# A change to a kernel

A Trainium2 kernel in Tile for eight cores. Each change is traced through the code before it is run; then its result is given, and at the end why.

## The inputs

From the reference program:

~~~python
kernel_name = 'mk_vit_tower_d1_tok_img768_r4_a41bc5'
~~~

The reference program's inputs, by name, type and shape, before any split over the cores:

~~~text
x: bfloat16 [16, 3, 96, 96]
L0_tok_conv_w: bfloat16 [192, 3, 16, 16]
L0_tok_conv_b: bfloat16 [192]
L0_tok_pos_table: bfloat16 [1024, 192]
L0_attn_w_in: bfloat16 [576, 192]
L0_attn_w_out: bfloat16 [192, 192]
L0_ffn_Wg: bfloat16 [128, 192]
L0_ffn_e_bias: bfloat16 [128]
L0_ffn_W_gate_up: bfloat16 [128, 192, 928]
L0_ffn_W_down: bfloat16 [128, 464, 192]
L0_ffn_Wsg: bfloat16 [192, 928]
L0_ffn_Wsu: bfloat16 [192, 928]
L0_ffn_Wsd: bfloat16 [928, 192]
~~~

## The kernel

This version passes the check below. Parts that the changes do not touch are left out, as marked.

~~~python
import contextlib
import numpy as np
import ml_dtypes
import concourse.bass as bass
from concourse import mybir
F32 = mybir.dt.float32
BF = mybir.dt.bfloat16
HF = mybir.dt.float16
I16 = mybir.dt.int16
I32 = mybir.dt.int32
ALU = mybir.AluOpType
ACT = mybir.ActivationFunctionType
AX = mybir.AxisListType
ALL8 = ("core_a", "core_b", "hbm")
NT = 6
CH = 96
T = 72
TP = 80
def input_shard_spec():
    return {"x": (ALL8, None, None, None)}
def _consts():
    bf = ml_dtypes.bfloat16
# ... lines 23 to 37 left out
    cb[81, 488:560] = 1.0
    jt = np.zeros((8, 128, NT), np.float32)
    for p in range(8):
        jt[p] = (p + 1 + 8 * np.arange(NT))[None, :]
    return ca.astype(bf), cb.astype(bf), jt
def kernel(tc, ins, outs):
# ... lines 44 to 48 left out
    V, S, P, G, Q = nc.vector, nc.scalar, nc.tensor, nc.gpsimd, nc.sync
    with contextlib.ExitStack() as es:
        sb = es.enter_context(tc.sbuf_pool(name="sb", bufs=1))
        ev1 = sb.tile([1, 8, 4], F32, name="ev1")
        ev2 = sb.tile([1, 8], F32, name="ev2")
        ev3 = sb.tile([1, 8, 8], F32, name="ev3")
        ev4 = sb.tile([1, 8], F32, name="ev4")
        ev5 = sb.tile([1, 8], F32, name="ev5")
        ev6 = sb.tile([96, 8, 12], F32, name="ev6")
        ev7 = sb.tile([96, 8, 4], F32, name="ev7")
        x2all = sb.tile([128, 5, 192], BF, name="x2all")
        wpall = sb.tile([128, 8, 82], BF, name="wpall")
        wwall = sb.tile([128, 8, 80], BF, name="wwall")
        rcv = sb.tile([TP, 8, 192], BF, name="rcv")
        fin = sb.tile([36, 8, 2, 192], BF, name="fin")
        x = ins["x"]
        ptab = ins["L0_tok_pos_table"]
        wgu_d, wd_d = ins["L0_ffn_W_gate_up"], ins["L0_ffn_W_down"]
        xs = sb.tile([96, 12, 96], BF, name="xs")
        def load_x(eng, b, c, sft):
            eng.dma_start(out=xs[32 * c + sft:32 * c + 32:2, 6 * b:6 * b + 6, 0:96 - 8 * sft],
                          in_=x[b, c].rearrange("(f k) w -> k f w", k=16)[:, :, 8 * sft:96])
        posA = sb.tile([82, 192], BF, name="posA")
        posB = sb.tile([81, 192], BF, name="posB")
        def load_pos(eng, k):
            src = ptab[k * 512:k * 512 + 480, :].rearrange("(l r) c -> l r c", r=160)[:, 0:27, :]
            eng.dma_start(out=(posB if k else posA)[0:81, :], in_=src)
        man = tc.manual_schedule(engines={mybir.EngineType.PE, mybir.EngineType.Activation, mybir.EngineType.DVE, mybir.EngineType.Pool})
        man.__enter__()
        dum = sb.tile([1, 4], F32, name="dum")
        V.memset(dum[:], 0.0)
        wz = sb.tile([128, 512], BF, name="wz")
        V.memset(wz[:], 0.0)
        cw = sb.tile([96, 2, 768], BF, name="cw")
        ca = sb.tile([128, 128], BF, name="ca")
        cb = sb.tile([128, 632], BF, name="cb")
        win = sb.tile([96, 6, 192], BF, name="win")
        wout = sb.tile([96, 2, 192], BF, name="wout")
        Q.dma_start(out=cw[:], in_=ins["L0_tok_conv_w"].rearrange("(t p) c k q -> p t (c k q)", p=96))
        S.dma_start(out=ca[:], in_=ca_d[:, :])
        load_x(G, 0, 0, 0)
        load_x(S, 0, 1, 0)
        S.activation(out=dum[0:1, 2:3], in_=dum[0:1, 3:4], func=ACT.Sqrt)
        Q.dma_start(out=win[:], in_=ins["L0_attn_w_in"].rearrange("(p t) c -> p t c", t=6))
        load_x(G, 0, 0, 1)
        load_x(Q, 0, 1, 1)
        load_x(G, 0, 2, 0)
        load_x(Q, 1, 1, 0)
        load_x(G, 0, 2, 1)
        load_x(Q, 1, 1, 1)
        load_x(G, 1, 0, 0)
        load_x(Q, 1, 2, 0)
        load_x(G, 1, 0, 1)
        load_x(G, 1, 2, 1)
        Q.dma_start(out=cb[:], in_=cb_d[:, :])
        load_pos(G, 0)
        load_pos(Q, 1)
        Q.dma_start(out=posA[81:82, :], in_=ins["L0_tok_conv_b"].rearrange("(o c) -> o c", o=1))
        Q.dma_start(out=wout[:], in_=ins["L0_attn_w_out"].rearrange("(p t) c -> p t c", t=2))
        wg = sb.tile([128, 192], BF, name="wg")
        Q.dma_start(out=wg[:], in_=ins["L0_ffn_Wg"][:, :])
        ebias = sb.tile([T, 128], BF, name="ebias")
        Q.dma_start(out=ebias[:], in_=ins["L0_ffn_e_bias"].rearrange("(o c) -> o c", o=1).broadcast_to([T, 128]))
        jcol = sb.tile([128, NT], F32, name="jcol")
        pid = Q.partition_id()
        Q.dma_start(out=jcol[:], in_=jt_d[bass.ds(pid, 1)].rearrange("o p j -> (o p) j"))
        wsg = sb.tile([96, 2, 928], BF, name="wsg")
        Q.dma_start(out=wsg[:], in_=ins["L0_ffn_Wsg"].rearrange("(k p) f -> p k f", k=2))
        wsu = sb.tile([96, 2, 928], BF, name="wsu")
        Q.dma_start(out=wsu[:], in_=ins["L0_ffn_Wsu"].rearrange("(k p) f -> p k f", k=2))
        wsd = sb.tile([116, 4, 384], BF, name="wsd")
        Q.dma_start(out=wsd[:], in_=ins["L0_ffn_Wsd"].rearrange("(a p b) f -> p a (b f)", a=4, b=2))
        cc = es.enter_context(tc.collective(
            replica_groups=[list(range(8))],
            shared_outs=[ev1[:], ev2[:], ev3[:], ev4[:], ev5[:], ev6[:], ev7[:], x2all[:], wpall[:], wwall[:], rcv[:], fin[:]], sems=12))
        sems = list(cc.sems)
        def xchg(k, out, in_, **kw):
            inc = cc.remote_dma_broadcast_einops(out, in_, remote_sem=sems[k], **kw)
            return lambda: cc.wait_inc(sems[k], inc, acquire=[out])
        idb = ca[:]
        tri = cb[:, 0:128]
        oneb = cb[:, 128:256]
        rind = cb[0:8, 256:384]
        slot = cb[:, 384:480]
        iotae = cb[:, 480:481]
        oha = cb[0:82, 488:560]
        ohb = cb[0:81, 560:632]
        onef = sb.tile([1, 128], F32, name="onef")
        V.memset(onef[:], 1.0 / 127.0)
        o127 = sb.tile([1, 128], F32, name="o127")
        V.memset(o127[:], 127.0)
        n1024 = sb.tile([128, 1], F32, name="n1024")
        V.memset(n1024[:], -1024.0)
        thr2 = sb.tile([128, 2], F32, name="thr2")
        V.memset(thr2[:, 0:1], 0.5)
        V.memset(thr2[:, 1:2], 96.5)
        eps5 = sb.tile([128, 1], F32, name="eps5")
        V.memset(eps5[:], 1e-5)
        vpad = sb.tile([96, 2, 2, 128], BF, name="vpad")
        V.memset(vpad[:], 0.0)
        apad = sb.tile([108, 4, 2, 64], BF, name="apad")
        V.memset(apad[:], 0.0)
        VM = sb.tile([128, 4, 384], BF, name="VM")
        V.memset(VM[:], 0.0)
        st1 = sb.tile([128, 4], F32, name="st1")
        V.memset(st1[:], 1e-8)
        st3 = sb.tile([128, 8], F32, name="st3")
        V.memset(st3[:], 3.0e38)
        x2b = sb.tile([TP, 192], BF, name="x2b")
        V.memset(x2b[:], 0.0)
        wp_ = sb.tile([128, 82], BF, name="wp_")
        V.memset(wp_[:], -1024.0)
        ww_ = sb.tile([128, 80], BF, name="ww_")
        V.memset(ww_[:], 0.0)
        oneT = sb.tile([128, T], F32, name="oneT")
        V.memset(oneT[:], 1.0)
        chs = sb.tile([T, 130], F32, name="chs")
        V.memset(chs[:], 3.0e38)
        idft = sb.tile([128, 128], F32, name="idft")
        G.tensor_copy(out=idft[:], in_=ca[:])
        idf = idft[:]
        hmt = sb.tile([96, 6], F32, name="hmt")
        G.tensor_copy(out=hmt[:], in_=cb[0:96, 481:487])
        with tc.psum_pool(name="psA", bufs=1) as ps:
            def ptile(shape, dt=F32, tag="tp", bufs=3):
                return ps.tile(shape, dt, tag=tag, bufs=bufs, name=tag)
            wps = ptile([128, 512], F32, "ht", 1)
            def heat(n, cols=256):
                for _ in range(n):
                    P.matmul(wps[:, 0:cols], lhsT=wz[:, 0:128], rhs=wz[:, 0:cols], start=True, stop=True)
            heat(7, 512)
            def colred(st, n, op, name):
                tp = ptile([n, 128], F32, "st", 2)
                P.transpose(tp[:], st, idf)
                r = sb.tile([n, 1], F32, name=name)
                V.tensor_reduce(out=r[:], in_=tp[:], op=op, axis=AX.X)
                return r
            def bcred(row, mul, f, op, name, n=8):
                o = ptile([128, n * f], F32, "st", 2)
                P.matmul(o[:], lhsT=mul[:], rhs=row, start=True, stop=True)
                g = sb.tile([128, f], F32, name=name)
                V.tensor_reduce(out=g[:], in_=o[:].rearrange("p (r f) -> p f r", r=n), op=op, axis=AX.X)
                return g
            def recip(a, n, name):
                r = sb.tile([128, n], F32, name=name)
                V.reciprocal(out=r[:], in_=a)
                return r
            cwp = sb.tile([96, 8, 2, 96], BF, name="cwp")
            cwv = cw[:].rearrange("p t (r m) -> p m t r", m=8)
            V.tensor_copy(out=cwp[:, 0:4], in_=cwv[:, 0:4])
            V.tensor_copy(out=cwp[:, 4:8], in_=cwv[:, 4:8])
            sw = sb.tile([128, 2], F32, name="sw")
            isw = sb.tile([128, 2], F32, name="isw")
            def wmax(i):
                tpw = ptile([1, 96], F32, "st", 2)
                P.transpose(tpw[:], wmx[:, i:i + 1], idf[0:96, 0:96])
                wm = sb.tile([1, 1], F32, name=f"wm{i}")
                V.tensor_reduce(out=wm[:], in_=tpw[:], op=ALU.max, axis=AX.X)
                return wm
            def wscale(i, wm):
                wb = ptile([128, 1], F32, "st", 2)
                P.matmul(wb[:], lhsT=onef[:], rhs=wm[:], start=True, stop=True)
                V.tensor_scalar(out=sw[:, i:i + 1], in0=wb[:], scalar1=1e-8 / 127.0, scalar2=None, op0=ALU.max)
                V.reciprocal(out=isw[:, i:i + 1], in_=sw[:, i:i + 1])
            wmx = sb.tile([96, 2], F32, name="wmx")
            V.tensor_reduce(out=wmx[:, 0:1], in_=win[:].rearrange("p a b -> p (a b)"), op=ALU.max, axis=AX.X, apply_absolute_value=True)
            cT = sb.tile([96, 8, 192], BF, name="cT")
            for g4 in range(2):
                tp = ptile([96, 4, 192], BF)
                for kk in range(4):
                    for t in range(2):
                        P.transpose(tp[:, kk, t * 96:t * 96 + 96], cwp[:, g4 * 4 + kk, t], idb[0:96, 0:96])
                (V.tensor_copy if g4 % 2 else S.copy)(out=cT[:, g4 * 4:g4 * 4 + 4, :], in_=tp[:])
            wraw = []
            for c in range(2):
                tp = ptile([96, 6, 96], BF)
                for t in range(6):
                    P.transpose(tp[:, t, :], win[:, t, c * 96:c * 96 + 96], idb[0:96, 0:96])
                wr = sb.tile([96, 576], BF, name=f"wraw{c}")
                S.copy(out=wr[:].rearrange("k (p t) -> k t p", t=6), in_=tp[:])
# ... lines 229 to 236 left out
            for k in range(8):
                P.matmul(hps[:], lhsT=xsf[:, k::16], rhs=cT[:, k, :], start=(k == 0), stop=False)
            P.matmul(hps[:], lhsT=ohb, rhs=posB[:], start=False, stop=False)
            P.matmul(hps[:], lhsT=oha, rhs=posA[:], start=False, stop=True)
            wq = [sb.tile([96, 576], I16, name=f"wq{c}") for c in range(2)]
            wT = [sb.tile([96, 576], HF, name=f"wT{c}") for c in range(2)]
            V.tensor_scalar(out=wq[0][:], in0=wraw[0][:], scalar1=isw[0:96, 0:1], scalar2=None, op0=ALU.mult)
            S.activation(out=wq[1][:], in_=wraw[1][:], func=ACT.Copy, scale=isw[0:96, 0:1])
            V.tensor_copy(out=wT[0][:], in_=wq[0][:])
            V.tensor_scalar(out=st1[96:128, 0:3], in0=isw[96:128, 0:1].to_broadcast([32, 3]), scalar1=1e-8, scalar2=None, op0=ALU.mult)
            h0 = sb.tile([T, 192], F32, name="h0")
            st_ln = sb.tile([T, 6], F32, name="st_ln")
            mv_ln = sb.tile([T, 2], F32, name="mv_ln")
            V.bn_stats(out=st_ln[:], in_=hps[:])
            V.bn_aggr(out=mv_ln[:], in_=st_ln[:])
            sd_ln = sb.tile([T, 1], F32, name="sd_ln")
            S.activation(out=sd_ln[:], in_=mv_ln[:, 1:2], func=ACT.Sqrt, bias=eps5[0:T, :])
            xT = sb.tile([96, 2, T], F32, name="xT")
            xh = sb.tile([96, 2, T], HF, name="xh")
            xo = sb.tile([96, 2, T], HF, name="xo")
            heat(10)
            V.tensor_copy(out=wT[1][:], in_=wq[1][:])
            rs_ln = sb.tile([T, 1], F32, name="rs_ln")
            V.reciprocal(out=rs_ln[:], in_=sd_ln[:])
            xl = sb.tile([T, 192], F32, name="xl")
# ... lines 262 to 271 left out
            woq = sb.tile([96, 2, 2, 96], I16, name="woq")
            woT = sb.tile([96, 2, 192], BF, name="woT")
# ... lines 274 to 283 left out
            for c in range(2):
                for t in range(2):
                    P.transpose(tpo[:, c, t, :], wout[:, t, c * 96:c * 96 + 96], idb[0:96, 0:96])
            S.activation(out=dum[0:1, 2:3], in_=sd_ln[0:1, 0:1], func=ACT.Exp, scale=0.0)
            wgT = sb.tile([96, 2, 128], F32, name="wgT")
            for i, dst in enumerate((qkq, qkk, qkv)):
# ... lines 290 to 294 left out
            w4 = sb.tile([128, 1], F32, name="w4")
# ... lines 296 to 302 left out
            tqs = [sb.tile([96, 2, T], I16, name=f"tq{i}") for i in range(3)]
            qm = sb.tile([96, 2, 2, 6, 36], BF, name="qm")
            tq0 = tqs[0][:].rearrange("p c (i n) -> p c i n", i=2)
            ki = sb.tile([96, 2, T], BF, name="ki")
            S.activation(out=tqs[1][:], in_=qkk[:], func=ACT.Copy, scale=f1[0:96, 1:2])
            V.tensor_scalar(out=tqs[0][:], in0=qkq[:], scalar1=f1[0:96, 0:1], scalar2=None, op0=ALU.mult)
            for h in range(3):
                V.tensor_scalar(out=qm[:, :, :, h, :], in0=tq0, scalar1=hmt[:, h:h + 1], scalar2=None, op0=ALU.mult)
            V.tensor_copy(out=ki[:], in_=tqs[1][:])
            S.activation(out=qm[:, :, :, 5, :], in_=tq0, func=ACT.Copy, scale=hmt[:, 5:6])
            for h in (3, 4):
                V.tensor_scalar(out=qm[:, :, :, h, :], in0=tq0, scalar1=hmt[:, h:h + 1], scalar2=None, op0=ALU.mult)
            S.activation(out=tqs[2][:], in_=qkv[:], func=ACT.Copy, scale=f1[0:96, 2:3])
            st2 = sb.tile([128, 1], F32, name="st2")
            V.tensor_scalar(out=st2[:], in0=f1[:, 0:1], scalar1=f1[:, 1:2], scalar2=r4[:], op0=ALU.mult, op1=ALU.mult)
# ... lines 318 to 330 left out
            rowm = sb.tile([108, 8], F32, name="rowm")
            V.tensor_reduce(out=rowm[:], in_=sp[:], op=ALU.max, axis=AX.X)
            sqk = sb.tile([128, 1], F32, name="sqk")
# ... lines 334 to 336 left out
            for c in range(2):
                for i in range(2):
                    P.matmul(vt[:, c * 2 + i, :], lhsT=vpad[:, c, i, :], rhs=idb[0:96, 0:96], start=True, stop=True)
            S.copy(out=VM[0:36, :, 0:336].rearrange("p b (i s) -> p b i s", s=112)[:, :, :, 0:16],
                   in_=vt[0:36, :, 0:48].rearrange("p b (i d) -> p b i d", d=16))
# ... lines 342 to 348 left out
            ss = sb.tile([128, 1], F32, name="ss")
            S1 = sb.tile([108, 8, 36], I16, name="S1")
            Ex = sb.tile([108, 8, 36], F32, name="Ex")
            rmx = sb.tile([108, 8], I16, name="rmx")
            H = [slice(0, 4), slice(4, 8)]
            V.tensor_scalar(out=rmx[:], in0=rowm[:], scalar1=f2[0:108, :], scalar2=None, op0=ALU.mult)
            V.tensor_scalar(out=S1[:, H[0]], in0=sp[:, H[0]], scalar1=f2[0:108, :], scalar2=None, op0=ALU.mult)
            V.tensor_scalar(out=ss[:], in0=g2[:], scalar1=sqk[:], scalar2=None, op0=ALU.mult)
            V.tensor_tensor(out=S1[:, H[0]], in0=S1[:, H[0]], in1=rmx[:, H[0]].unsqueeze(2).to_broadcast([108, 4, 36]), op=ALU.subtract)
            S.activation(out=Ex[:, H[0]], in_=S1[:, H[0]], func=ACT.Exp, scale=ss[0:108, :])
            V.tensor_scalar(out=S1[:, H[1]], in0=sp[:, H[1]], scalar1=f2[0:108, :], scalar2=None, op0=ALU.mult)
            V.tensor_tensor(out=S1[:, H[1]], in0=S1[:, H[1]], in1=rmx[:, H[1]].unsqueeze(2).to_broadcast([108, 4, 36]), op=ALU.subtract)
            S.activation(out=Ex[:, H[1]], in_=S1[:, H[1]], func=ACT.Exp, scale=ss[0:108, :])
            heat(16)
            for hf in H:
# ... lines 364 to 368 left out
            rs = sb.tile([108, 8], F32, name="rs")
            V.reciprocal(out=rs[:], in_=st3[0:108, :])
            V.tensor_tensor(out=Ex[:], in0=Ex[:], in1=rs[:].unsqueeze(2).to_broadcast([108, 8, 36]), op=ALU.mult)
            wscale(1, wm1)
            s1v = sb.tile([128, 1], F32, name="s1v")
# ... lines 374 to 380 left out
            aT = sb.tile([128, 4, 108], BF, name="aT")
            st4 = sb.tile([128, 1], F32, name="st4")
            heat(5)
            for q2 in range(2):
                V.tensor_scalar(out=apad[:, 2 * q2:2 * q2 + 2, :, 0:36], in0=Ex[:, 4 * q2:4 * q2 + 4].rearrange("p (b t) k -> p b t k", t=2),
                                scalar1=f3[0:108, :], scalar2=128.0, op0=ALU.mult, op1=ALU.add)
                for b in (2 * q2, 2 * q2 + 1):
                    P.transpose(tp[:, b, :], apad[:, b].rearrange("p t k -> p (t k)"), idb[0:108, 0:108])
            V.tensor_scalar(out=st4[:], in0=f3[:], scalar1=rv8[:], scalar2=None, op0=ALU.mult)
            V.tensor_scalar(out=aT[:], in0=tp[:], scalar1=-128.0, scalar2=None, op0=ALU.add)
# ... lines 391 to 404 left out
            sav = sb.tile([128, 1], F32, name="sav")
# ... lines 406 to 412 left out
            ct = sb.tile([96, 2, T], I16, name="ct")
            V.tensor_scalar(out=ct[:], in0=cp[:], scalar1=f4[0:96, :], scalar2=None, op0=ALU.mult)
            ci = sb.tile([96, 2, T], BF, name="ci")
            V.tensor_copy(out=ci[:], in_=ct[:])
            st5 = sb.tile([128, 1], F32, name="st5")
            V.tensor_scalar(out=st5[:], in0=f4[:], scalar1=rav[:], scalar2=None, op0=ALU.mult)
            S.activation(out=dum[0:1, 0:1], in_=f4[0:1, :], func=ACT.Sqrt)
            heat(9)
            yp = ptile([96, 2, T], F32, "mm", 2)
# ... lines 422 to 428 left out
            sco = sb.tile([128, 1], F32, name="sco")
            V.tensor_scalar(out=sco[:], in0=g4[:], scalar1=sav[:], scalar2=None, op0=ALU.mult)
            xq = sb.tile([96, 2, T], F32, name="xq")
            xqh = sb.tile([96, 2, T], I16, name="xqh")
            V.tensor_scalar(out=xqh[:], in0=xT[:], scalar1=f1[0:96, 3:4], scalar2=None, op0=ALU.mult)
            V.tensor_scalar(out=xq[:], in0=xqh[:], scalar1=g1[0:96, 3:4], scalar2=None, op0=ALU.mult)
            wgm = sb.tile([128, 6], F32, name="wgm")
            V.bn_stats(out=wgm[:], in_=wg[:])
            wgv = sb.tile([128, 2], F32, name="wgv")
            V.bn_aggr(out=wgv[:], in_=wgm[:])
            wgc = sb.tile([128, 192], F32, name="wgc")
# ... lines 440 to 444 left out
            sy = sb.tile([128, 1], F32, name="sy")
            r = sb.tile([96, 2, T], F32, name="r")
            yq = sb.tile([96, 2, T], I16, name="yq")
# ... lines 448 to 455 left out
            st6 = sb.tile([96, 12], F32, name="st6")
# ... lines 457 to 459 left out
            st7 = sb.tile([96, 4], F32, name="st7")
# ... lines 461 to 464 left out
            mv = sb.tile([96, 2, 2], F32, name="mv")
            for c in range(2):
                V.bn_aggr(out=mv[:, c, :], in_=ev6[:, :, 6 * c:6 * c + 6])
            rs6 = sb.tile([96, 2], F32, name="rs6")
            sd6 = sb.tile([96, 2], F32, name="sd6")
            S.activation(out=sd6[:], in_=mv[:, :, 1], func=ACT.Sqrt, bias=eps5[0:96, :])
            w7()
            gx = sb.tile([96, 2], F32, name="gx")
            V.tensor_reduce(out=gx[:], in_=ev7[:, :, 0:2].rearrange("p r f -> p f r"), op=ALU.max, axis=AX.X)
            gn = sb.tile([96, 2], F32, name="gn")
# ... lines 475 to 477 left out
            V.tensor_tensor(out=gx[:], in0=gx[:], in1=gn[:], op=ALU.max)
            V.reciprocal(out=rs6[:], in_=sd6[:])
            gs = sb.tile([96, 2], F32, name="gs")
            V.tensor_tensor(out=gs[:], in0=gx[:], in1=rs6[:], op=ALU.mult)
            heat(24)
            tp7 = ptile([1, 2, 96], F32, "st", 2)
            for c in range(2):
                P.transpose(tp7[:, c, :], gs[:, c:c + 1], idf[0:96, 0:96])
            rn = sb.tile([96, 2, T], F32, name="rn")
            V.tensor_scalar(out=rn[:, 0], in0=r[:, 0], scalar1=mv[:, 0, 0:1], scalar2=rs6[:, 0:1], op0=ALU.subtract, op1=ALU.mult)
            m7 = sb.tile([1, 1], F32, name="m7")
            V.tensor_reduce(out=m7[:], in_=tp7[:].rearrange("o c p -> o (c p)"), op=ALU.max, axis=AX.X)
            heat(3)
            b7 = ptile([128, 1], F32, "st", 2)
            P.matmul(b7[:], lhsT=onef[:], rhs=m7[:], start=True, stop=True)
            V.tensor_scalar(out=rn[:, 1], in0=r[:, 1], scalar1=mv[:, 1, 0:1], scalar2=rs6[:, 1:2], op0=ALU.subtract, op1=ALU.mult)
            heat(8)
            s7 = sb.tile([128, 1], F32, name="s7")
            V.tensor_scalar(out=s7[:], in0=b7[:], scalar1=1e-8 / 127.0, scalar2=None, op0=ALU.max)
            f7 = recip(s7[:], 1, "f7")
            rnh = sb.tile([96, 2, T], I16, name="rnh")
            V.tensor_scalar(out=rnh[:], in0=rn[:], scalar1=f7[0:96, :], scalar2=None, op0=ALU.mult)
            rq = sb.tile([96, 2, T], BF, name="rq")
            V.tensor_copy(out=rq[:], in_=rnh[:])
            hp = ptile([T, 192], F32, "mm", 2)
            for c in range(2):
                P.matmul(hp[:, 96 * c:96 * c + 96], lhsT=rq[:, c, :], rhs=idb[0:96, 0:96], start=True, stop=True)
            h1 = sb.tile([T, 192], F32, name="h1")
            V.scalar_tensor_tensor(out=h1[:], in0=hp[:], scalar=s7[0:T, :], in1=h0[:], op0=ALU.mult, op1=ALU.add)
            heat(3)
            tph = ptile([96, 2, T], F32)
            for k in range(2):
                P.transpose(tph[:, k, :], h1[:, 96 * k:96 * k + 96], idf[0:T, 0:T])
            st_l2 = sb.tile([T, 6], F32, name="st_l2")
            V.bn_stats(out=st_l2[:], in_=h1[:])
            mv_l2 = sb.tile([T, 2], F32, name="mv_l2")
            V.bn_aggr(out=mv_l2[:], in_=st_l2[:])
            sd_l2 = sb.tile([T, 1], F32, name="sd_l2")
            S.activation(out=sd_l2[:], in_=mv_l2[:, 1:2], func=ACT.Sqrt, bias=eps5[0:T, :])
            S.activation(out=dum[0:1, 0:1], in_=sd_l2[0:1, :], func=ACT.Sigmoid)
            h1T = sb.tile([96, 2, T], F32, name="h1T")
            V.tensor_copy(out=h1T[:], in_=tph[:])
            rs_l2 = sb.tile([T, 1], F32, name="rs_l2")
            V.reciprocal(out=rs_l2[:], in_=sd_l2[:])
            heat(5)
            lp = ptile([T, 128], F32, "mm", 2)
            for k in range(2):
                P.matmul(lp[:], lhsT=h1T[:, k, :], rhs=wgT[:, k, :], start=(k == 0), stop=(k == 1))
            V.tensor_scalar(out=x2b[0:T, :], in0=h1[:], scalar1=mv_l2[:, 0:1], scalar2=rs_l2[:], op0=ALU.subtract, op1=ALU.mult)
            heat(3)
            wx2 = xchg(6, x2all[:], x2b[:], repeat="R (t q) c -> S (R q) t c", sizes={"q": 16})
            tp = ptile([96, 2, T], BF)
            for k in range(2):
                P.transpose(tp[:, k, :], x2b[0:T, 96 * k:96 * k + 96], idb[0:T, 0:T])
            sig = sb.tile([T, 128], F32, name="sig")
            S.activation(out=sig[:], in_=lp[:], func=ACT.Sigmoid, scale=rs_l2[:])
            x2Tb = sb.tile([96, 2, T], BF, name="x2Tb")
            S.copy(out=x2Tb[:], in_=tp[:])
            heat(8)
            sint = sb.tile([116, 8, T], BF, name="sint")
            sgp, sup = [None, None], [None, None]
            def sh_gu(hf):
                gp = ptile([116, 4, CH], F32)
                up = ptile([116, 4, CH], F32)
                for w_, dst in ((wsg, gp), (wsu, up)):
                    for m in range(4):
                        st = (2 * hf + m // 2) * 232 + m % 2
                        for k in range(2):
                            P.matmul(dst[:, m, 0:T], lhsT=w_[:, k, st:st + 231:2], rhs=x2Tb[:, k, :], start=(k == 0), stop=(k == 1))
                sgp[hf], sup[hf] = gp, up
            def sh_act(hf):
                sg = sb.tile([116, 4, T], BF, name=f"ssg{hf}")
                S.activation(out=sg[:], in_=sgp[hf][:, :, 0:T], func=ACT.Silu)
                return sg
            S.activation(out=dum[0:1, 1:2], in_=sig[0:1, 0:1], func=ACT.Silu)
            V.tensor_tensor(out=chs[:, 0:128], in0=sig[:], in1=ebias[:], op=ALU.add)
            mx8 = sb.tile([T, 8], F32, name="mx8")
            V.max(out=mx8[:], in_=chs[:])
            rep = sb.tile([T, 130], F32, name="rep")
            V.match_replace(out=rep[:], in_to_replace=mx8[:], in_values=chs[:], imm_value=-3.0e38)
            msk = sb.tile([T, 128], BF, name="msk")
            V.tensor_tensor(out=msk[:], in0=rep[:, 0:128], in1=chs[:, 0:128], op=ALU.not_equal)
            sh_gu(0)
            tpm = ptile([128, T], BF, "st", 2)
            P.transpose(tpm[:], msk[:], idb[0:T, 0:T])
            big = sb.tile([128, T], F32, name="big")
            S.activation(out=big[:], in_=tpm[:], func=ACT.Identity, scale=1100.0, bias=n1024[:])
            cs = sb.tile([128, T], F32, name="cs")
            V.tensor_tensor_scan(out=cs[:], data0=oneT[:], data1=tpm[:], initial=0.0, op0=ALU.mult, op1=ALU.add)
            V.tensor_tensor(out=wp_[:, 0:T], in0=cs[:], in1=big[:], op=ALU.min)
            G.tensor_copy(out=wp_[:, 80:81], in_=cs[:, T - 1:T])
            wpo = xchg(7, wpall[:], wp_[:], repeat="R p f -> S p R f")
            sg0 = sh_act(0)
            wsel = sb.tile([T, 128], F32, name="wsel")
            wsum = sb.tile([T, 1], F32, name="wsum")
            V.scalar_tensor_tensor(out=wsel[:], in0=sig[:], scalar=1.0, in1=msk[:], op0=ALU.mult, op1=ALU.mult, accum_out=wsum[:])
            V.tensor_scalar(out=wsum[:], in0=wsum[:], scalar1=1e-20, scalar2=None, op0=ALU.add)
            V.reciprocal(out=wsum[:], in_=wsum[:])
            wselb = sb.tile([T, 128], BF, name="wselb")
            V.tensor_scalar(out=wselb[:], in0=wsel[:], scalar1=wsum[:], scalar2=2.5, op0=ALU.mult, op1=ALU.mult)
            heat(4)
            sh_gu(1)
            heat(4)
            tpw = ptile([128, T], BF, "st", 2)
            P.transpose(tpw[:], wselb[:], idb[0:T, 0:T])
            sg1 = sh_act(1)
            S.copy(out=ww_[:, 0:T], in_=tpw[:])
            www = xchg(8, wwall[:], ww_[:], repeat="R p f -> S p R f")
            V.tensor_tensor(out=sint[:, 0:4, :], in0=sup[0][:, :, 0:T], in1=sg0[:], op=ALU.mult)
            V.tensor_tensor(out=sint[:, 4:8, :], in0=sup[1][:, :, 0:T], in1=sg1[:], op=ALU.mult)
            hsh = sb.tile([T, 192], F32, name="hsh")
            wpo()
            cnt = wpall[:, :, 80]
            tot = sb.tile([128, 1], F32, name="tot")
            V.tensor_reduce(out=tot[:], in_=cnt, op=ALU.add, axis=AX.X)
            ab = sb.tile([128, 2], BF, name="ab")
            V.tensor_tensor(out=ab[:], in0=tot[:].to_broadcast([128, 2]), in1=thr2[:], op=ALU.is_gt)
            heat(7)
            ip = ptile([128, 2], F32, "st", 2)
            P.matmul(ip[:], lhsT=tri, rhs=ab[:], start=True, stop=False, skip_group_check=True)
            P.matmul(ip[:, 1:2], lhsT=oneb, rhs=ab[:, 0:1], start=False, stop=True, skip_group_check=True)
            ntp = ptile([1, 2], F32, "st", 2)
            P.matmul(ntp[:], lhsT=oneb[:, 0:1], rhs=ab[:], start=True, stop=True)
            inc = sb.tile([128, 8], F32, name="inc")
            V.tensor_tensor_scan(out=inc[:], data0=oneT[:, 0:8], data1=cnt, initial=0.0, op0=ALU.mult, op1=ALU.add)
            idx = sb.tile([128, 2], F32, name="idx")
            V.tensor_tensor(out=idx[:], in0=ip[:], in1=ab[:], op=ALU.mult)
            ysh = ptile([T, 192], F32, "mm", 2)
            def ysh_mm(ms):
                for m in ms:
                    P.matmul(ysh[:], lhsT=sint[:, m, :], rhs=wsd[:, m // 2, 192 * (m % 2):192 * (m % 2) + 192], start=(m == 0), stop=(m == 7))
            ysh_mm(range(3))
            sel = sb.tile([128, 2, NT], BF, name="sel")
            V.tensor_tensor(out=sel[:], in0=jcol[:, 0:NT].unsqueeze(1).to_broadcast([128, 2, NT]), in1=idx[:].unsqueeze(2).to_broadcast([128, 2, NT]), op=ALU.is_equal)
            ep = ptile([1, NT], F32, "st", 2)
            P.matmul(ep[:], lhsT=iotae, rhs=sel[:, 0, :], start=True, stop=False)
            P.matmul(ep[:], lhsT=iotae, rhs=sel[:, 1, :], start=False, stop=True)
            off = sb.tile([128, 8], BF, name="off")
            V.tensor_tensor(out=off[:], in0=inc[:], in1=cnt, op=ALU.subtract)
            s2 = sb.tile([128, 2, NT], BF, name="s2")
            V.tensor_tensor(out=s2[:, 0, :], in0=sel[:, 0, :], in1=sel[:, 1, :], op=ALU.add)
            V.tensor_scalar(out=s2[:, 1, :], in0=sel[:, 1, :], scalar1=-96.0, scalar2=None, op0=ALU.mult)
            ei = sb.tile([1, NT], I32, name="ei")
            V.tensor_copy(out=ei[:], in_=ep[:])
            nti = sb.tile([1, 2], F32, name="nti")
            V.tensor_copy(out=nti[:], in_=ntp[:])
            nt_i = sb.tile([1, 1], I32, name="nt_i")
            V.tensor_tensor(out=nt_i[:], in0=nti[:, 0:1], in1=nti[:, 1:2], op=ALU.add)
            wgu, wdn = [], []
            def load_w(e, a, b, halves=1):
                n = 928 // halves
                for f0 in range(0, 928, n):
                    Q.dma_start(out=a[:, :, f0:f0 + n], in_=wgu_d[bass.ds(e, 1)].rearrange("o (k p) f -> p (o k) f", k=2)[:, :, f0:f0 + n])
                Q.dma_start(out=b[:], in_=wd_d[bass.ds(e, 1)].rearrange("o (a p b) f -> p (o a) (b f)", a=2, b=2))
            for j in range(NT):
                a = sb.tile([96, 2, 928], BF, name=f"wgu{j}")
                b = sb.tile([116, 2, 384], BF, name=f"wdn{j}")
                e = Q.value_load(ei[0:1, j:j + 1], min_val=0, max_val=127)
                load_w(e, a, b, 2 if j == 0 else 1)
                wgu.append(a)
                wdn.append(b)
            wmr0 = sb.tile([128, 5, 8, 16], BF, name="wmr0")
            S.copy(out=wmr0[:], in_=wpall[:, :, 0:80].rearrange("p r (t q) -> p t r q", q=16))
            heat(2)
            www()
            wmr1 = sb.tile([128, 5, 8, 16], BF, name="wmr1")
            S.copy(out=wmr1[:], in_=wwall[:].rearrange("p r (t q) -> p t r q", q=16))
            op_ = ptile([8, NT], F32, "st", 2)
            P.matmul(op_[:], lhsT=off[:], rhs=s2[:, 0, :], start=True, stop=False)
            P.matmul(op_[:], lhsT=oneb[:, 0:8], rhs=s2[:, 1, :], start=False, stop=True)
            offs = sb.tile([8, NT], BF, name="offs")
            V.tensor_copy(out=offs[:], in_=op_[:])
            pcp = ptile([128, 5, NT], F32, "st", 2)
            pc = sb.tile([128, 5, NT], F32, name="pc")
            pw = sb.tile([128, 5, NT], F32, name="pw")
            for t in range(5):
                P.matmul(pcp[:, t, :], lhsT=wmr0[:, t].rearrange("p r q -> p (r q)"), rhs=s2[:, 0, :], start=(t == 0), stop=False, skip_group_check=True)
            pcw = ptile([128, 5, NT], F32, "st", 2)
            for t in range(5):
                P.matmul(pcw[:, t, :], lhsT=wmr1[:, t].rearrange("p r q -> p (r q)"), rhs=s2[:, 0, :], start=True, stop=True)
            for t in range(5):
                P.matmul(pcp[:, t, :], lhsT=rind, rhs=offs[:], start=False, stop=True, skip_group_check=True)
            ysh_mm(range(3, 8))
            V.tensor_copy(out=pc[:], in_=pcp[:])
            st_ = {}
            tiles = {}
            def tl(nm, shape, dt, j):
                k = (nm, min(j, NT - 1))
                if k not in tiles:
                    tiles[k] = sb.tile(shape, dt, name=f"{nm}{k[1]}")
                return tiles[k]
            pcx = sb.tile([128, 5, 1], F32, name="pcx")
            pwx = sb.tile([128, 5, 1], F32, name="pwx")
            def cols(j):
                return (pc, pw, j) if j < NT else (pcx, pwx, 0)
            def mk_O(j):
                O = tl("O", [128, 5, CH], BF, j)
                pc_, _, c = cols(j)
                if j == 0:
                    for t in range(5):
                        V.tensor_scalar(out=O[:, t, :], in0=slot, scalar1=pc[:, t, j:j + 1], scalar2=None, op0=ALU.is_equal)
                else:
                    V.tensor_tensor(out=O[:], in0=slot.unsqueeze(1).to_broadcast([128, 5, CH]),
                                    in1=pc_[:, :, c:c + 1].to_broadcast([128, 5, CH]), op=ALU.is_equal)
                st_[j] = {"O": O}
            def mk_D(j):
                D = tl("D", [128, 5, 128], BF, j)
                _, pw_, c = cols(j)
                V.tensor_tensor(out=D[:], in0=idb.unsqueeze(1).to_broadcast([128, 5, 128]),
                                in1=pw_[:, :, c:c + 1].to_broadcast([128, 5, 128]), op=ALU.mult)
                st_[j]["D"] = D
            mk_O(0)
            wx2()
            g0p = ptile([96, 192], F32)
            def gather_mm(j, xg):
                O = st_[j]["O"]
                for t in range(5):
                    for k in range(2):
                        P.matmul(xg[:, 96 * k:96 * k + 96], lhsT=x2all[:, t, 96 * k:96 * k + 96], rhs=O[:, t, :], start=(t == 0 and k == 0), stop=(t == 4),
                                 skip_group_check=True)
                xgs = tl("xgs", [96, 2, CH], BF, j)
                V.tensor_copy(out=xgs[:].rearrange("p a b -> p (a b)"), in_=xg[:])
                st_[j].update(xgs=xgs)
            heat(1)
            V.tensor_tensor(out=hsh[:], in0=ysh[:], in1=h1[:], op=ALU.add)
            V.tensor_copy(out=pw[:], in_=pcw[:])
            gather_mm(0, g0p)
            heat(7)
        with tc.psum_pool(name="psB", bufs=1) as ps:
            def ptile(shape, dt, tag, bufs=1):
                return ps.tile(shape, dt, tag=tag, bufs=bufs, name=tag)
            acc = [ptile([128, 512], F32, f"acc{i}") for i in range(2)]
            def gather(j):
                gather_mm(j, ptile([96, 192], F32, "xg"))
            def transp(j):
                O, D = st_[j]["O"], st_[j]["D"]
                OT = tl("OT", [CH, 5, 128], BF, j)
                ota = ptile([CH, 512], F32, "ot")
                for t in range(4):
                    P.matmul(ota[:, 128 * t:128 * t + 128], lhsT=O[:, t, :], rhs=D[:, t, :], start=(t == 0), stop=True, skip_group_check=True)
                otb = st_[j]["ub"][0:CH, 384:512]
                P.matmul(otb, lhsT=O[:, 4, :], rhs=D[:, 4, :], start=True, stop=True, skip_group_check=True)
                S.copy(out=OT[:, 0:4, :].rearrange("p a b -> p (a b)"), in_=ota[:])
                S.copy(out=OT[:, 4, :], in_=otb)
                st_[j]["OT"] = OT
            def gateup(j):
# ... lines 724 to 728 left out
                for gi, dst in ((0, gp), (1, up)):
                    for m in range(4):
                        st = gi * 464 + (m // 2) * 232 + m % 2
                        for k in range(2):
                            P.matmul(dst[:, m, :], lhsT=wgu[j][:, k, st:st + 231:2], rhs=xgs[:, k, :], start=(k == 0), stop=(k == 1))
                sg = tl("sg", [116, 4, CH], BF, j)
                S.activation(out=sg[:], in_=gp[:], func=ACT.Silu)
                it = tl("it", [116, 4, CH], BF, j)
                V.tensor_tensor(out=it[:], in0=up, in1=sg[:], op=ALU.mult)
                st_[j]["it"] = it
            def down(j):
                it = st_[j]["it"]
                yp = ptile([CH, 200], F32, "y", 2)
                for m in range(4):
                    P.matmul(yp[:, 0:192], lhsT=it[:, m, :], rhs=wdn[j][:, m // 2, 192 * (m % 2):192 * (m % 2) + 192], start=(m == 0), stop=(m == 3))
                ys = tl("ys", [CH, 192], BF, j)
                S.copy(out=ys[:], in_=yp[:, 0:192])
                st_[j]["ys"] = ys
            def combine(j):
                OT, ys = st_[j]["OT"], st_[j]["ys"]
                for t, b, o, c0, c1 in ((0, 0, 0, 0, 192), (1, 0, 192, 0, 192), (2, 0, 384, 0, 128), (2, 1, 0, 128, 192), (3, 1, 64, 0, 192), (4, 1, 256, 0, 192)):
                    P.matmul(acc[b][:, o:o + c1 - c0], lhsT=OT[:, t, :], rhs=ys[:, c0:c1], start=(j == 0 and o == 0), stop=True,
                             skip_group_check=True)
            NS = NT - 1
            mk_O(1)
            mk_D(0)
            for j in range(NS):
# ... lines 756 to 762 left out
                mk_D(j + 1)
                if j + 2 < NT:
                    mk_O(j + 2)
            combine(NS - 1)
            part = sb.tile([128, 5, 192], BF, name="part")
            pf = part[:].rearrange("p a b -> p (a b)")
            def acc_out():
                V.tensor_copy(out=pf[:, 0:512], in_=acc[0][:])
                S.copy(out=pf[:, 512:960], in_=acc[1][:, 0:448])
            acc_out()
            man.__exit__(None, None, None)
            nreg = nc.values_load(nt_i[0:1, 0:1], min_val=0, max_val=256)
            with tc.If(nreg > 8 * NS):
                def round_(j):
                    gather(j)
                    gateup(j)
                    transp(j)
                    down(j)
                    combine(j)
                round_(NS)
                jcx = sb.tile([128, 1], F32, name="jcx")
                V.tensor_copy(out=jcx[:], in_=jcol[:, NS:NS + 1])
                with tc.For_i(8 * NT, nreg, 8):
                    NX = 1
                    V.tensor_scalar(out=jcx[:], in0=jcx[:], scalar1=8.0, scalar2=None, op0=ALU.add)
                    xsel = sb.tile([128, 2, 1], BF, name="xsel")
                    V.tensor_tensor(out=xsel[:, :, 0], in0=jcx[:].to_broadcast([128, 2]), in1=idx[:], op=ALU.is_equal)
                    xep = ptile([1, NX], F32, "xg")
                    P.matmul(xep[:], lhsT=iotae, rhs=xsel[:, 0, :], start=True, stop=False)
                    P.matmul(xep[:], lhsT=iotae, rhs=xsel[:, 1, :], start=False, stop=True)
                    xei = sb.tile([1, NX], I32, name="xei")
                    V.tensor_copy(out=xei[:], in_=xep[:])
                    xs2 = sb.tile([128, 2, NX], BF, name="xs2")
                    V.tensor_tensor(out=xs2[:, 0, :], in0=xsel[:, 0, :], in1=xsel[:, 1, :], op=ALU.add)
                    V.tensor_scalar(out=xs2[:, 1, :], in0=xsel[:, 1, :], scalar1=-96.0, scalar2=None, op0=ALU.mult)
                    xop = ptile([8, NX], F32, "ot")
                    P.matmul(xop[:], lhsT=off[:], rhs=xs2[:, 0, :], start=True, stop=False)
                    P.matmul(xop[:], lhsT=oneb[:, 0:8], rhs=xs2[:, 1, :], start=False, stop=True)
                    xoffs = sb.tile([8, NX], BF, name="xoffs")
                    V.tensor_copy(out=xoffs[:], in_=xop[:])
                    xpc = ptile([128, 5, NX], F32, "g")
                    for t in range(5):
                        P.matmul(xpc[:, t, :], lhsT=wmr0[:, t].rearrange("p r q -> p (r q)"), rhs=xs2[:, 0, :], start=True, stop=False)
                        P.matmul(xpc[:, t, :], lhsT=rind, rhs=xoffs[:], start=False, stop=True)
                    xpw = ptile([128, 5, NX], F32, "u")
                    for t in range(5):
                        P.matmul(xpw[:, t, :], lhsT=wmr1[:, t].rearrange("p r q -> p (r q)"), rhs=xs2[:, 0, :], start=True, stop=True)
                    V.tensor_copy(out=pcx[:], in_=xpc[:])
                    V.tensor_copy(out=pwx[:], in_=xpw[:])
                    e = Q.value_load(xei[0:1, 0:1], min_val=0, max_val=127)
                    load_w(e, wgu[NS], wdn[NS])
                    wgu.append(wgu[NS])
                    wdn.append(wdn[NS])
                    mk_O(NT)
                    mk_D(NT)
                    round_(NT)
                acc_out()
            w = xchg(9, rcv[:], part[:], rearrange="R (S q) t c -> S (t q) R c", sizes={"q": 16})
# ... lines 821 to 825 left out
            for r_ in range(8):
                P.matmul(fp[:], lhsT=idb[0:TP, 0:TP], rhs=rcv[:, r_, :], start=(r_ == 0), stop=(r_ == 7))
            ob = sb.tile([T, 192], BF, name="ob")
            V.tensor_tensor(out=ob[:], in0=fp[0:T, :], in1=hsh[:], op=ALU.add)
            w = xchg(10, fin[:], ob[:], repeat="R (p e) f -> S p R e f", sizes={"e": 2})
            w()
        Q.dma_start(out=outs[0].rearrange("b t f -> (b t) f").rearrange("(r p e) f -> p r (e f)", r=8, e=2),
                    in_=fin[:].rearrange("p r e f -> p r (e f)"))
~~~

## The check

Each version is built for the chip and then run in the instruction-level simulator with its race detector on. The run must end, and the outputs must be finite and agree with the reference within bounds. A version can fail by a data race, a semaphore race, a deadlock, NaN or inf, wrong values, a read of memory that it has not written, or a refusal by the build. The simulator fills memory that was never written with NaN and refuses most reads of bytes that still belong to an earlier tile. Tile gives a tile its slot at its first write; tiles of one tag take their slots in the order in which the code first writes them, while other ready work may be reordered; a deadlock over slots is found when the kernel is built. The race detector takes semaphore waits and drains, with what follows from them, as order. Queue order serves between TensorE's matmuls and transposes, except in the row-tile case below; on another engine it does not order a compute instruction's write after an earlier compute instruction's read, whatever the distance. It also counts as data races, when nothing orders them, two engines on one PSUM bank and 32-partition quadrant, reads included; two matmuls from different row tiles of one tiling mode into one bank and quadrant; and two Pool instructions in which different Q7 cores both read or both write the same 16 partitions, the cores being counted from each operand's start partition. A wait on an engine's compute instruction covers its earlier compute instructions. Most reads of SBUF or PSUM bytes last written under another tensor's name are refused, padding included.

## Change 1, to the kernel above

~~~diff
--- before.py
+++ after.py
@@ -137,8 +137,9 @@
         V.memset(onef[:], 1.0 / 127.0)
         o127 = sb.tile([1, 128], F32, name="o127")
         V.memset(o127[:], 127.0)
-        n1024 = sb.tile([128, 1], F32, name="n1024")
+        n1024 = sb.tile([1, T], BF, name="n1024")
         V.memset(n1024[:], -1024.0)
+        id1104 = sb.tile([T, T], BF, name="id1104")
         thr2 = sb.tile([128, 2], F32, name="thr2")
         V.memset(thr2[:, 0:1], 0.5)
         V.memset(thr2[:, 1:2], 96.5)
@@ -549,6 +550,7 @@
                 sg = sb.tile([116, 4, T], BF, name=f"ssg{hf}")
                 S.activation(out=sg[:], in_=sgp[hf][:, :, 0:T], func=ACT.Silu)
                 return sg
+            G.tensor_scalar(out=id1104[:], in0=idb[0:T, 0:T], scalar1=1104.0, scalar2=None, op0=ALU.mult)
             S.activation(out=dum[0:1, 1:2], in_=sig[0:1, 0:1], func=ACT.Silu)
             V.tensor_tensor(out=chs[:, 0:128], in0=sig[:], in1=ebias[:], op=ALU.add)
             mx8 = sb.tile([T, 8], F32, name="mx8")
@@ -557,11 +559,12 @@
             V.match_replace(out=rep[:], in_to_replace=mx8[:], in_values=chs[:], imm_value=-3.0e38)
             msk = sb.tile([T, 128], BF, name="msk")
             V.tensor_tensor(out=msk[:], in0=rep[:, 0:128], in1=chs[:, 0:128], op=ALU.not_equal)
+            big = ptile([128, T], F32, "st", 2)
+            P.matmul(big[:], lhsT=oneb[0:1, :], rhs=n1024[:], start=True, stop=False)
             sh_gu(0)
             tpm = ptile([128, T], BF, "st", 2)
             P.transpose(tpm[:], msk[:], idb[0:T, 0:T])
-            big = sb.tile([128, T], F32, name="big")
-            S.activation(out=big[:], in_=tpm[:], func=ACT.Identity, scale=1100.0, bias=n1024[:])
+            P.matmul(big[:], lhsT=msk[:], rhs=id1104[:], start=False, stop=True)
             cs = sb.tile([128, T], F32, name="cs")
             V.tensor_tensor_scan(out=cs[:], data0=oneT[:], data1=tpm[:], initial=0.0, op0=ALU.mult, op1=ALU.add)
             V.tensor_tensor(out=wp_[:, 0:T], in0=cs[:], in1=big[:], op=ALU.min)
@@ -598,17 +601,18 @@
             P.matmul(ip[:, 1:2], lhsT=oneb, rhs=ab[:, 0:1], start=False, stop=True, skip_group_check=True)
             ntp = ptile([1, 2], F32, "st", 2)
             P.matmul(ntp[:], lhsT=oneb[:, 0:1], rhs=ab[:], start=True, stop=True)
+            abf = sb.tile([128, 2], F32, name="abf")
+            V.tensor_copy(out=abf[:], in_=ab[:])
             inc = sb.tile([128, 8], F32, name="inc")
             V.tensor_tensor_scan(out=inc[:], data0=oneT[:, 0:8], data1=cnt, initial=0.0, op0=ALU.mult, op1=ALU.add)
-            idx = sb.tile([128, 2], F32, name="idx")
-            V.tensor_tensor(out=idx[:], in0=ip[:], in1=ab[:], op=ALU.mult)
             ysh = ptile([T, 192], F32, "mm", 2)
             def ysh_mm(ms):
                 for m in ms:
                     P.matmul(ysh[:], lhsT=sint[:, m, :], rhs=wsd[:, m // 2, 192 * (m % 2):192 * (m % 2) + 192], start=(m == 0), stop=(m == 7))
             ysh_mm(range(3))
             sel = sb.tile([128, 2, NT], BF, name="sel")
-            V.tensor_tensor(out=sel[:], in0=jcol[:, 0:NT].unsqueeze(1).to_broadcast([128, 2, NT]), in1=idx[:].unsqueeze(2).to_broadcast([128, 2, NT]), op=ALU.is_equal)
+            for i in range(2):
+                V.tensor_scalar(out=sel[:, i, :], in0=jcol[:, 0:NT], scalar1=ip[:, i:i + 1], scalar2=abf[:, i:i + 1], op0=ALU.is_equal, op1=ALU.mult)
             ep = ptile([1, NT], F32, "st", 2)
             P.matmul(ep[:], lhsT=iotae, rhs=sel[:, 0, :], start=True, stop=False)
             P.matmul(ep[:], lhsT=iotae, rhs=sel[:, 1, :], start=False, stop=True)
@@ -619,6 +623,8 @@
             V.tensor_scalar(out=s2[:, 1, :], in0=sel[:, 1, :], scalar1=-96.0, scalar2=None, op0=ALU.mult)
             ei = sb.tile([1, NT], I32, name="ei")
             V.tensor_copy(out=ei[:], in_=ep[:])
+            idx = sb.tile([128, 2], F32, name="idx")
+            V.tensor_tensor(out=idx[:], in0=ip[:], in1=ab[:], op=ALU.mult)
             nti = sb.tile([1, 2], F32, name="nti")
             V.tensor_copy(out=nti[:], in_=ntp[:])
             nt_i = sb.tile([1, 1], I32, name="nt_i")
~~~

### Trace

1. The diff, in order.
   - Constants: `n1024` goes from [128,1] F32 to [1,72] BF, and `id1104` [72,72] BF is declared.
   - Pool: one added `G.tensor_scalar` writes `id1104` from `idb[0:T, 0:T]`.
   - Routing mask: `big` goes from an SBUF tile to a PSUM tile of tag "st" (bufs 2). Two matmuls, one before `sh_gu(0)` and one after the `tpm` transpose, replace the ScalarE activation.
   - Expert rank: an added `abf` [128,2] F32 copies `ab`, and the `idx` product leaves its place before `ysh`.
   - `sel`: one three-dimensional `tensor_tensor` becomes two `tensor_scalar` calls that read `ip[:, i:i + 1]` and `abf[:, i:i + 1]`.
   - `idx` is now computed after the `ei` copy and before `nti`.

2. Constants: are they exact and written? `V.memset(n1024[:], -1024.0)` writes all of the [1,72] tile, and -1024 is a power of two. In bf16 the spacing between 1024 and 2048 is 8, and 1104 = 138 × 8, so it is exact. `id1104` is written whole by the Pool line before its only reader, the second `big` matmul. Its input `ca` was loaded and already read by `G.tensor_copy(out=idft[:], in_=ca[:])`. Both Pool operands are in SBUF and start at partition 0, so each Q7 core stays within its own partitions. The Pool compute neighbours are the earlier `hmt` copy and the later `wp_[:, 80:81]` copy, and neither touches `id1104`.

3. Value of `big`. The first matmul has K=1: `oneb[0:1, :]` as [1,128] against [1,72] gives -1024 everywhere, if `oneb` holds ones. That fill is in the left-out part of `_consts`, but `P.matmul(ntp[:], lhsT=oneb[:, 0:1]...)` uses it as a counting vector. The second gives out[e,t] = sum over t' of msk[t',e] × 1104 × I[t',t] = 1104 × msk[t,e]. The sum is 80 for a chosen pair and -1024 otherwise. The old values were 76 and -1024. `cs` is a running count over 72 tokens, so it is at most 72, and `min(cs, big)` gives the same result in both versions.

4. Is the accumulation group of `big` disturbed? It opens with start=True, then `sh_gu(0)` writes tag "tp" tiles and the transpose writes `tpm`, the other "st" slot. The Trainium skill's PSUM page says a first matmul clears the bits of its own 2 KiB bank and written quadrants only. Tiles are padded to one bank, so no other group clears `big`'s bits. Both matmuls cover 128 output partitions and the same 72 columns, and both operand ranges start at partition 0, so no other row tile enters the bank.

5. Slots for `big` and `tpm`. Before them `tp7` and `b7` were the last "st" tiles; both were read by VectorE long before (`m7`, `s7`). `big` and `tpm` fill both slots. `tpm` is last read by the scan, `big` by the `min` into `wp_`. The next "st" first write is `tpw`, whose input `wselb` comes later on VectorE than that `min`. Nothing that the scan or the `min` needs sits behind `tpw`, so this pair drains. The `min` reads only one PSUM tensor, `big`, beside `cs` in SBUF, which is legal.

6. `sel` as two `tensor_scalar` calls. `scalar1` is an fp32 pointer in PSUM and `scalar2` an fp32 pointer in SBUF. The VectorE page requires two pointer scalars to share a dtype, and `abf` was made F32 for that. The PSUM page states that pointer scalars do not count towards the one-PSUM-tensor rule. The result is (jcol == ip) × ab. Formerly idx = ip × ab was compared with jcol, whose values begin at 1, so ab = 0 never matched. The results agree.

7. Now the slots of "st" around the moved `idx`. After `tpw` is copied by `S.copy(out=ww_[:, 0:T], in_=tpw[:])`, the code first-writes `ip`, then `ntp`, then `ep`. With bufs 2, `ip` takes one slot and `ntp` the other. The first matmul into `ep` needs one of them back. Which reads must end first?
   - `ip`: the two `sel` calls, and `V.tensor_tensor(out=idx[:], in0=ip[:], in1=ab[:], op=ALU.mult)`.
   - `ntp`: `V.tensor_copy(out=nti[:], in_=ntp[:])`.

8. The same trip before the change: `idx` stood ahead of `sel` and was the only reader of `ip`. It released that slot, `ep` took it, `ei` read `ep`, and then `nti` released `ntp` for `op_`. One slot was always free in time.

9. The trip after the change, in VectorE order: `abf`, `inc`, `sel` 0, `sel` 1, `off`, `s2` twice, `ei`, `idx`, `nti`. In TensorE order: `ip` (two matmuls), `ntp`, `ysh_mm(range(3))`, `ep`. VectorE gets through `s2` using only `ip`, `wpall` and SBUF. Next it stands at `V.tensor_copy(out=ei[:], in_=ep[:])`, which needs both `ep` matmuls. TensorE stands at the first `ep` matmul, which needs the release of `ip` (after `idx`) or `ntp` (after `nti`). Both releases are behind `ei` on VectorE.

10. Can reordering break the cycle? `idx` depends only on `ip` and `ab`, and `nti` only on `ntp`, so a free scheduler could lift either over `ei`. This region, though, lies between `man.__enter__()` and `man.__exit__(None, None, None)`, and `tc.manual_schedule(engines={...})` names PE, Activation, DVE and Pool. Both queues in the cycle are therefore held to the written order. No third slot exists: every `ptile` call with "st" passes 2. No other engine reads `ip` or `ntp`, so no release can come from elsewhere.

11. Remaining places. `idx` is otherwise read only inside `tc.For_i`, long after its new position, so its value would be in time. `abf` is written before `sel`. The added SBUF is small: `id1104` and `n1024` are 144 bytes per partition each, and the old `big` of 288 bytes leaves.

12. Weighing. The mask arithmetic, the pointer scalars and the `big` accumulation all hold. The `idx` move keeps `ip` alive past `ei` while `ntp` is also still held, so `ep` has no slot: TensorE's `ep` waits for VectorE's `idx` or `nti`, and these wait behind `ei` for `ep`. Nothing data-dependent enters, so the cycle should appear at build time, before any value is computed. The forecast is a deadlock over the "st" slots; the remaining doubt is whether the manual schedule lets VectorE work pass `ei`.

Verdict before the run: it deadlocks (chance of passing: 7 in 100).

### Result

The version deadlocked.

~~~text
concourse.bass_interp.DeadlockException: Deadlock detected!
Tile st_904 (needed by I-905, InstMatmult from kernel.py::617) is waiting for a slot of tag 'st' (without tag= or offset=, a tile's tag is its name) of pool 'psA' (bufs=2); all of that tag's slots are held by st_888, st_891.
If the tiles on a line above must be live at the same time, raise bufs= for their tag or give some of them another tag.
Core 0, ins I-906, InstMatmult from kernel.py::618 deadlocked waiting for instruction I-905, InstMatmult from kernel.py::617 to start in instruction I-906
Core 0, ins I-913, InstTensorCopy from kernel.py::625 deadlocked waiting for instruction I-906, InstMatmult from kernel.py::618 to complete in instruction I-913
Core 0, ins I-915, InstTensorTensor from kernel.py::627 deadlocked waiting for instruction I-913, InstTensorCopy from kernel.py::625 to start in instruction I-915
Core 0, ins I-917, InstTensorCopy from kernel.py::629 deadlocked waiting for instruction I-915, InstTensorTensor from kernel.py::627 to start in instruction I-917
Core 0, ins I-919, InstTensorTensor from kernel.py::631 deadlocked waiting for instruction I-917, InstTensorCopy from kernel.py::629 to complete in instruction I-919
Core 0, ins I-923, InstTensorLoad from kernel.py::641 deadlocked waiting for instruction I-913, InstTensorCopy from kernel.py::625 to complete in instruction I-923
Core 0, ins I-925, InstRegisterAlu from kernel.py::641 deadlocked waiting for instruction I-923, InstTensorLoad from kernel.py::641 to start in instruction I-925
Core 0, ins I-927, InstRegisterAlu from kernel.py::641 deadlocked waiting for instruction I-923, InstTensorLoad from kernel.py::641 to start in instruction I-927
Core 0, ins I-929, InstRegisterAlu from kernel.py::641 deadlocked waiting for instruction I
~~~

## Trying a fix

Steps 7, 9 and 10 found this fault. The message agrees: `st_904` is `ep`, its matmul I-905 finds both "st" slots held by `st_888` and `st_891` (`ip`, `ntp`); I-913, the `ei` copy, waits for I-906, I-915 (`idx`) for I-913, I-917 (`nti`) for I-915. The message is cut. A repair must release `ip` before `ei`; moving only `idx` above it keeps the new `sel`.

~~~diff
--- before.py
+++ after.py
@@ -622,8 +622,8 @@
             V.tensor_tensor(out=s2[:, 0, :], in0=sel[:, 0, :], in1=sel[:, 1, :], op=ALU.add)
             V.tensor_scalar(out=s2[:, 1, :], in0=sel[:, 1, :], scalar1=-96.0, scalar2=None, op0=ALU.mult)
+            idx = sb.tile([128, 2], F32, name="idx")
+            V.tensor_tensor(out=idx[:], in0=ip[:], in1=ab[:], op=ALU.mult)
             ei = sb.tile([1, NT], I32, name="ei")
             V.tensor_copy(out=ei[:], in_=ep[:])
-            idx = sb.tile([128, 2], F32, name="idx")
-            V.tensor_tensor(out=idx[:], in0=ip[:], in1=ab[:], op=ALU.mult)
             nti = sb.tile([1, 2], F32, name="nti")
             V.tensor_copy(out=nti[:], in_=ntp[:])
~~~

With `idx` ahead of `ei`, VectorE's last read of `ip` needs only `ip` and `ab`, so `ep` gets that slot and `ei` can follow; `nti` then frees `ntp` for `op_`. No tile or instruction is added. The open risk lies in faults that the deadlock hid: the `big` accumulation around `sh_gu(0)`, the PSUM pointer scalar in `sel`, and the Pool write of `id1104`. The trace found each of these sound, so a pass is likely. Chance of passing: 87 in 100.

The patched version passed the check.

The run confirms that the order with `idx` before `ei` clears the cycle; it was not run on a chip. The patch cures the fault and gives up one part: `idx` again runs ahead of `ei`. "A repair must release `ip`" is too narrow: `nti` ahead of `ei` would release `ntp` instead. "`nti` then frees `ntp` for `op_`" is unproved, since `ei` frees the slot of `ep` earlier. No run tested the kept hunks singly.

## Why change 1 failed

The rule that decides the case comes from the stated check and from the manual schedule: a tile takes its slot at its first write, and each named engine keeps its written order. With two slots held, at least one release must therefore not wait, through data or through queue order, for the first write of the third tile. Before the change `idx` stood before `sel` and was the only reader of `ip`, so that slot came free without waiting for `ep`.

On a chip. The build stops while the instructions are being ordered, so no program exists and nothing reaches a chip.

The trace in hindsight. The forecast was right, and step 9 decided it.

Step 8's "released `ntp` for `op_`" is unproved: `ei` frees the slot of `ep` before `nti` runs, so either slot could serve `op_`.

Step 12's remaining doubt, whether VectorE work could pass `ei`, is settled by the "to start" waits, as step 10 had argued. Step 10's "every `ptile` call with "st" passes 2" covers printed lines only, but the message gives bufs=2 for the tag. The patched version keeps the mask, `big` and pointer-scalar hunks and passes, which agrees with steps 2 to 6 for these hunks taken together.

To carry over. When the last read of a PSUM tile is moved later under a manual schedule, list the tiles of its tag that are still held at the next first write. Check that at least one release does not itself wait for that write, either through its data or by standing behind a waiting instruction in an engine's written order.
